# A change to a kernel

A Trainium2 kernel in raw Bass. Each change is traced through the code before it is run; then its result is given, and at the end why.

## The inputs

The reference program's inputs, by name, type and shape:

~~~text
x: float32 [8, 256, 256]
ctx_512: float32 [8, 1601, 64]
L0_xattn_Wq: float32 [2048, 256]
L0_xattn_w_kc_q: float32 [16, 128, 192]
L0_xattn_w_kc_kv: float32 [16, 128, 64]
L0_xattn_W_qr: float32 [16, 192, 64]
L0_xattn_W_kr: float32 [16, 64, 64]
L0_xattn_Wo: float32 [256, 2048]
L0_ffn_W_r: float32 [256, 1]
L0_ffn_b_r: float32 [1]
L0_ffn_W1: float32 [256, 1024]
L0_ffn_b1: float32 [1024]
L0_ffn_W2: float32 [1024, 256]
L0_ffn_b2: float32 [256]
L0_ffn_position_ids: int32 [4, 512]
L0_ffn_cache_position: int32 [512]
L1_xattn_Wq: float32 [256, 256]
L1_xattn_Wkv_expand: float32 [512, 64]
L1_xattn_Wout: float32 [256, 256]
L1_ffn_Wg: float32 [256, 8]
L1_ffn_W1: float32 [8, 256, 352]
L1_ffn_W3: float32 [8, 256, 352]
L1_ffn_W2: float32 [8, 352, 256]
L1_ffn_sw1: float32 [256, 352]
L1_ffn_sw3: float32 [256, 352]
L1_ffn_sw2: float32 [352, 256]
~~~

## The kernel

This version passes the check below. Parts that the changes do not touch are left out, as marked.

~~~python
from contextlib import ExitStack
import numpy as np
import concourse.bass as bass
from concourse import mybir
ALU = mybir.AluOpType
ACT = mybir.ActivationFunctionType
F32 = mybir.dt.float32
F16 = mybir.dt.float16
BF16 = mybir.dt.bfloat16
U32 = mybir.dt.uint32
AX = mybir.AxisListType
P = 128
BF_NP = mybir.dt.np(BF16)
B, S, D = 8, 256, 256
L = 1601
ST = S // P
NT = B * ST
DK = D // P
H0, K0, DC, DCQ, R0 = 16, 128, 64, 192, 64
LT = -(-L // P)
# ... lines 21 to 26 stand in the diff
SHIFT_ROWS = 16
SHIFT_MUL = 1.0 / (SHIFT_ONE * SHIFT_ROWS)
LN_1024 = float(np.log(1024.0))
LIVE = []
def new_semaphore(nc, name):
    LIVE.append(nc.alloc_semaphore(name))
    return LIVE[-1]
def clear_semaphores(nc):
    nc.all_engine_barrier()
    nc.clear_and_free_semaphores(list(LIVE))
# ... lines 37 to 45 left out
def rstd_refined(nc, link, rstd, root, agg, tmp):
# ... lines 47 to 49 left out
    link(nc.vector.scalar_tensor_tensor(out=tmp, in0=var, scalar=EPS, in1=tmp, op0=ALU.add, op1=ALU.mult))
    link(nc.vector.tensor_scalar(tmp, tmp, -0.5, 1.5, ALU.mult, ALU.add))
    link(nc.vector.tensor_tensor(rstd, rstd, tmp, ALU.mult))
def phase_weights(nc, ctx, t, keep):
    def sb(name, shape, dt=F32):
        return ctx.enter_context(nc.sbuf_tensor(name, shape, dt))
    def sem(name):
        return new_semaphore(nc, name)
    wqk = sb("a_wqk", [P, H0 * (D + DCQ)])
    wq = wqk[:, 0:H0 * D].rearrange("p (h d) -> p h d", h=H0)
    wkcq = wqk[:, H0 * D:H0 * (D + DCQ)].rearrange("p (h q) -> p h q", h=H0)
    w2p = wqk[:, 0:H0 * DK * DCQ].bitcast(F16).rearrange("p (h t q) -> p h t q", h=H0, t=2)
    wqr = sb("a_wqr", [HALF, H0, 2, R0])
# ... lines 63 to 66 left out
    w2 = sb("a_w2", [P, H0, DK * DCQ])
    rT = sb("a_rT", [R0, H0, DCQ + DC])
    m = sb("a_m", [HALF, H0, 2, DC])
    m2 = w2[0:HALF].rearrange("p h q -> p (h q)")[:, 0:H0 * 4 * DC].rearrange("p (h a b d) -> p h a b d",
# ... lines 71 to 73 left out
    rot = [sb(f"a_rot{i}", [P, LT, DC]) for i in range(2)]
    cosk = sb("a_cosk", [P, LT, DC])
    sink = sb("a_sink", [P, LT, DC])
    kv = keep["kv"]
    junk = sb("a_junk", [P, DK * DCQ])
# ... lines 79 to 105 left out
    in_t, kv_zeroed, rotated, kv_turned, roped = (sem("in_t"), sem("kv_zeroed"), sem("rotated"),
                                                  sem("kv_turned"), sem("roped"))
# ... lines 108 to 114 left out
    with nc.Block() as block:
        @block.sync
        def _(sp):
            for g in range(H0 // 4):
                heads = slice(4 * g, 4 * g + 4)
# ... lines 120 to 129 left out
            def load_context(b):
                sp.dma_start(kv[:, b, 0:LT - 1, :],
                             t["ctx_512"][b, 0:(LT - 1) * P, :].rearrange("(t p) d -> p t d", p=P)
                             ).then_inc(in_k[b], 16)
                sp.dma_start(kv[0:LLAST, b, LT - 1, :], t["ctx_512"][b, (LT - 1) * P:L, :]).then_inc(in_k[b], 16)
# ... lines 135 to 140 left out
            sp.dma_start(t["w2_scr"].rearrange("h p c -> p h c"),
                         wqk[:, 0:H0 * DK * DCQ].rearrange("p (h c) -> p h c", h=H0)).then_inc(stored, 16)
# ... lines 143 to 149 left out
        def _(pool):
            nc.gpsimd.memset(kv[:, :, LT - 1, :], 0.0).then_inc(kv_zeroed, 1)
            pool.wait_ge(in_t, 32)
            h = DC // 2
            for b in range(B):
                r = rot[b % 2]
                pool.wait_ge(in_k[b], 32)
                if b >= 2:
                    pool.wait_ge(roped, b - 1)
# ... lines 159 to 165 left out
                if b < POOL_SUMS:
                    nc.gpsimd.tensor_tensor(kv[:, b], kv[:, b], r[:], ALU.add).then_inc(roped, 1)
        @block.tensor
        def _(pe):
            for h in range(H0):
# ... lines 171 to 174 left out
                for c in range(DK):
                    mm = pe.matmul(psA[h % 4][:, c * DCQ:(c + 1) * DCQ], wq[:, h, c * P:(c + 1) * P],
# ... lines 177 to 182 left out
            for g in range(H0 // 2):
                n = A_RT + g
                pe.wait_ge(a_done, n - 3)
                for u in range(2):
                    h, o = 2 * g + u, u * (DCQ + DC)
                    for e in range(2):
                        pe.transpose(psA[n % 4][0:R0, o + e * HALF:o + (e + 1) * HALF], wqr[:, h, e, :],
                                     ident[0:HALF, 0:HALF])
                    mm = pe.transpose(psA[n % 4][0:R0, o + DCQ:o + DCQ + DC], wkr[:, h, :], ident[0:DC, 0:DC])
# ... lines 192 to 201 left out
            for g in range(N_M):
# ... lines 203 to 206 left out
                for u in range(2):
                    h = 2 * g + u
                    for e in range(2):
                        mm = pe.matmul(psD[n % 4][0:HALF, (2 * u + e) * DC:(2 * u + e + 1) * DC],
                                       rT[:, h, e * HALF:(e + 1) * HALF], rT[:, h, DCQ:DCQ + DC],
# ... lines 212 to 237 left out
        def _(act):
            act.dma_start(x[:], t["x"].rearrange("b (s p) d -> p (b s) d", p=P)).then_inc(in_x, 16)
            act.wait_ge(consts, 3)
            for h in range(H0):
# ... lines 242 to 244 left out
                nc.scalar.activation(junk[:], psA[h % 4][:, 0:DK * DCQ], ACT.Square,
                                     accum_out=norms[:, h:h + 1]).then_inc(norms_ready, 1)
                nc.scalar.activation(w2[:, h, :], psA[h % 4][:, 0:DK * DCQ], ACT.Copy).then_inc(a_done, 1)
# ... lines 248 to 263 left out
            for h in range(H0):
                act.wait_ge(norms_ready, H0 + h)
                nc.scalar.activation(junk[0:HALF, 0:2 * DC], m[:, h, :, :].rearrange("p e d -> p (e d)"),
                                     ACT.Square,
                                     accum_out=norms[0:HALF, H0 + h:H0 + h + 1]).then_inc(norms_ready, 1)
# ... lines 269 to 277 left out
        def _(dve):
# ... lines 279 to 292 left out
            for j in range(NT):
                nc.vector.tensor_scalar(x[:, j, :], x[:, j, :], agg[:, j, 0:1], rstd[:, j:j + 1],
                                        ALU.subtract, ALU.mult).then_inc(xln_ready, 1)
            dve.wait_ge(d_full, 1)
            nc.vector.tensor_scalar(nsum[:, 0:H0], psD[0][:, 0:H0], 1e-30, None, ALU.add).then_inc(d_done, 1)
# ... lines 298 to 303 left out
            def split(h):
                nc.vector.tensor_scalar(w2p[:, h, 0, :], w2[:, h, :], w_scale[:, h:h + 1], None,
                                        ALU.mult).then_inc(w2p_done, 1)
            def split_rest(h):
                dve.wait_ge(w2p_done, H0 + h)
                nc.vector.scalar_tensor_tensor(out=w2p[:, h, 1, :], in0=w2[:, h, :], scalar=w_scale[:, h:h + 1],
                                               in1=w2p[:, h, 0, :], op0=ALU.mult,
                                               op1=ALU.subtract).then_inc(w2p_done, 1)
            for h in range(H0):
                split(h)
            for g in range(N_M):
# ... lines 315 to 318 left out
                nc.vector.tensor_copy(m[:, 2 * g:2 * g + 2, :, :].rearrange("p h e d -> p (h e d)"),
                                      psD[n % 4][0:HALF, 0:4 * DC]).then_inc(d_done, 1)
# ... lines 321 to 330 left out
            link(nc.vector.tensor_scalar(bound[:], bound[:], 4.0 * D, 1e-30, ALU.mult, ALU.add))
# ... lines 332 to 337 left out
            for k in range(2):
                nc.vector.tensor_tensor(
                    m2[:, :, :, k, :], m[:],
                    m_scale[0:HALF, :].unsqueeze(2).unsqueeze(3).broadcast_to([HALF, H0, 2, DC]),
                    ALU.mult).then_inc(m2_ready, 1)
            for g in range(N_XT):
                n = D_XT + g
                dve.wait_ge(xh_done, g + 1)
                nc.vector.tensor_tensor(keep["xl"][:, :, 256 * g:256 * (g + 1)],
                                        psD[n % 4][:].rearrange("p (c s) -> p c s", c=DK),
                                        keep["xh"][:, :, 256 * g:256 * (g + 1)], ALU.subtract).then_inc(d_done, 1)
            for b in range(B):
                if b < POOL_SUMS:
                    dve.wait_ge(roped, b + 1)
                else:
                    dve.wait_ge(kv_turned, b + 1)
                    link(nc.vector.tensor_tensor(kv[:, b], kv[:, b], rot[b % 2][:], ALU.add))
                nc.vector.tensor_reduce(keep["amax"][:, b:b + 1], kv[:, b], AX.XY, ALU.max,
                                        apply_absolute_value=True).then_inc(amax_ready, 1)
            dve.wait_ge(amax_ready, B)
def phase_context(nc, ctx, t, keep):
    def sb(name, shape, dt=F32):
        return ctx.enter_context(nc.sbuf_tensor(name, shape, dt))
    def sem(name):
        return new_semaphore(nc, name)
# ... lines 363 to 367 left out
    ps = [ctx.enter_context(nc.psum_tensor(f"b_ps{i}", [P, 1024], F16)) for i in range(8)]
    in_ident, chain = sem("in_ident"), sem("b_chain")
    aall_ready = sem("aall_ready")
    v_ready, kt_full, k1_done, k2_done = sem("v_ready"), sem("kt_full"), sem("k1_done"), sem("k2_done")
    filled, high_copied = sem("b_filled"), sem("high_copied")
    V, KK1, KK2 = keep["V"], keep["KK1"], keep["KK2"]
    FIRST = 7
    jobs = [(b, lo, hi) for b in range(B) for lo, hi in ((0, FIRST), (FIRST, LT))]
    with nc.Block() as block:
        @block.sync
# ... lines 378 to 384 stand in the diff
        @block.gpsimd
        def _(pool):
            nc.gpsimd.partition_all_reduce(aall[:], amax[:], P, bass.bass_isa.ReduceOp.max
                                           ).then_inc(aall_ready, 1)
            pool.wait_ge(aall_ready, 1)
            nc.gpsimd.memset(KK2[0:2 * SHIFT_ROWS, :], SHIFT_ONE).then_inc(filled, 1)
            pool.wait_ge(filled, 1)
            nc.gpsimd.memset(KK2[2 * SHIFT_ROWS:DC, :], 0.0).then_inc(filled, 1)
            pool.wait_ge(filled, 2)
        @block.vector
        def _(dve):
# ... lines 396 to 400 left out
            def copy_high(b):
                dve.wait_ge(k1_done, 2 * b + 2)
                nc.vector.tensor_copy(KK2[DC:P, b * L:(b + 1) * L], KK1[DC:P, b * L:(b + 1) * L]
# ... lines 404 to 407 left out
            link(nc.vector.tensor_reduce(ktop[:], aall[:], AX.X, ALU.max))
            link(nc.vector.tensor_scalar(ktop[:], ktop[:], 1e-30, 1.0 / QK_TOP, ALU.add, ALU.mult))
# ... lines 410 to 413 left out
            for b in range(B):
                link(nc.vector.tensor_scalar(V[:, b, :, DC:2 * DC], kv[:, b], kscale[:, 0:1], None, ALU.mult))
                nc.vector.scalar_tensor_tensor(out=V[:, b, :, 0:DC], in0=kv[:, b], scalar=kscale[:, 0:1],
                                               in1=V[:, b, :, DC:2 * DC], op0=ALU.mult,
                                               op1=ALU.subtract).then_inc(v_ready, 1)
# ... lines 419 to 422 left out
        def _(pe):
            pe.wait_ge(in_ident, 16)
            for n, (b, lo, hi) in enumerate(jobs):
# ... lines 426 to 428 left out
                for i in range(lo, hi):
                    r = P if i < LT - 1 else LLAST
                    mm = pe.transpose(ps[n % 8][:, (i - lo) * P:(i - lo) * P + r], V[0:r, b, i, 0:2 * DC],
# ... lines 432 to 434 left out
        def _(act):
            act.dma_start(keep["ident16"][:], t["ident16"]).then_inc(in_ident, 16)
            for n, (b, lo, hi) in enumerate(jobs):
                w = min(hi * P, L) - lo * P
                act.wait_ge(kt_full, n + 1)
                if b % 2 == 0:
                    nc.scalar.activation(KK2[DC:P, b * L + lo * P:b * L + lo * P + w], ps[n % 8][DC:P, 0:w],
                                         ACT.Copy).then_inc(k2_done, 1)
                nc.scalar.activation(KK1[:, b * L + lo * P:b * L + lo * P + w], ps[n % 8][:, 0:w],
                                     ACT.Copy).then_inc(k1_done, 1)
def phase_attention0(nc, ctx, t, keep):
    def sb(name, shape, dt=F32):
        return ctx.enter_context(nc.sbuf_tensor(name, shape, dt))
    def sem(name):
        return new_semaphore(nc, name)
    HALF_L = 400
    TAIL = L - 3 * HALF_L
    AHEAD = 4
# ... lines 453 to 473 stand in the diff
    acc = [sb(f"c_acc{i}", [P, ST, W]) for i in range(2)]
    psS = [ctx.enter_context(nc.psum_tensor(f"c_psS{i}", [P, 1024], F32)) for i in range(2)]
# ... lines 476 to 481 stand in the diff
    qh_done, ql_done = sem("qh_done"), sem("ql_done")
# ... lines 483 to 508 stand in the diff
            queue.dma_start(part[:, c0:c1], whole[:, bass.ds(b * L + c0, c1 - c0)]).then_inc(in_kk[g], 16)
    def refill_values(queue, b, g):
        lo, hi = GROUPS[g]
        queue.dma_start(vb[:, lo:hi, :], V[:, bass.ds(b, 1), lo:hi, :].rearrange("p o t w -> p (o t) w")
                     ).then_inc(in_v[g], 16)
    with nc.Block() as block:
# ... lines 515 to 521 stand in the diff
                refill_maxima(sp, 0, half)
            for n in range(AHEAD - 1):
                sp.wait_ge(qb_full, n + 1)
                load_w2(n + 1)
                sp.wait_ge(qk_full, n + 1)
                load_m(n + 1)
            sp.sem_inc(sent[0], 16)
            sp.sem_inc(sent[1], 16)
            def step(n, u, b=None):
                if b is not None and u == 2:
# ... lines 532 to 552 left out
                sp.wait_ge(qk_full, n + 4)
# ... lines 554 to 572 left out
            for u in range(2):
                sp.wait_ge(sent[u], 16 + 16 * (H0 // 2))
            sp.dma_start(keep["wvo"], t["wvo_scr"]).then_inc(keep["in_wvo"], 16)
            sp.dma_start(keep["acc0"].rearrange("p h s w -> p h (s w)"),
                         t["acc_scr"][0:H0].rearrange("h p s w -> p h (s w)")).then_inc(keep["in_acc0"], 16)
            batch_steps(B - 1, 0)
            for u in range(2):
                sp.wait_ge(sent[u], 16 + 16 * (N // 2))
            sp.wait_ge(in_w2, 16 * (N + 4))
            for g in range(4):
# ... lines 583 to 589 stand in the diff
        def _(pe):
            def q_big(n, e, cs=tuple(range(DK))):
# ... lines 592 to 600 stand in the diff
            def q_lat(n):
                pe.wait_ge(rope_added, n + 1)
                pe.wait_ge(in_m, 16 * (n + 1))
                for e in range(2):
                    mm = pe.matmul(psQ[:, 0:S], ms[:, e, :], roped[:, e, :], start=(e == 0), stop=(e == 1))
                mm.then_inc(qk_full, 1)
            def maxima(n, k, slot):
                st, half = divmod(k, 2)
                if k == 0 and not (isinstance(n, int) and n == 0):
                    pe.wait_ge(shift_done, n)
# ... lines 611 to 618 stand in the diff
                    mm = pe.transpose(shiftT[:, st, :], mcol[:, st, :], ident16[:])
                mm.then_inc(shift_full, 1)
            def scores(n, g, slot, part=None):
                lo, hi = GROUPS[g]
                k0, k1 = part or (0, 2 * (hi - lo))
                if k0 == 0:
                    pe.wait_ge(exp_done, 4 * n + g + 1)
                for k in range(k0, k1):
                    one, i = divmod(k, hi - lo)
                    src, mov = ((kk1, q1), (kk2, q2))[one]
                    r = P if lo + i < LT - 1 else LLAST
                    mm = pe.matmul(psS[g % 2][0:r, i * S:(i + 1) * S],
                                   src[:, (lo + i) * P:(lo + i) * P + r], mov[slot][:, :],
                                   start=(one == 0 and i % 2 == 0), stop=(one == 1), skip_group_check=True)
                if k1 == 2 * (hi - lo):
                    mm.then_inc(s_full, 1)
            def values(n, g, part=None):
                lo, hi = GROUPS[g]
                t0, t1 = part or (0, hi - lo)
# ... lines 638 to 646 stand in the diff
                    for st in range(ST):
                        c0 = (i - lo) * S + st * P
                        pe.matmul(psV[:, st * W:(st + 1) * W], high[0:r, c0:c0 + P],
                                  vb[0:r, i, :],
                                  start=(i == 0 and st == 0), stop=False, skip_group_check=True)
                        mm = pe.matmul(psV[:, st * W + DC:(st + 1) * W], rest[g][0:r, c0:c0 + P],
                                       vb[0:r, i, DC:W],
                                       start=False, stop=(i == LT - 1), skip_group_check=True)
                if lo + t1 == hi:
# ... lines 656 to 661 stand in the diff
            for n in range(2):
# ... lines 663 to 669 stand in the diff
                q_big(n + 1, 1)
                for k in range(1, 4 - n):
                    maxima(n, k, n)
                if n == 0:
                    pe.wait_ge(mcol_done, 2)
                    shift(0)
                q_lat(n + 1)
            pe.wait_ge(shift_done, 1)
            for g in range(4):
                pe.wait_ge(in_kk[g], 32)
                pe.wait_ge(in_v[g], 16)
# ... lines 681 to 709 left out
        def _(act):
            def q_high(n, slot):
                act.wait_ge(qk_full, n + 1)
                nc.scalar.activation(q1[slot][:], psQ[:, 0:S], ACT.Copy).then_inc(qh_done, 1)
            def shift_copy(n, slot):
                act.wait_ge(shift_full, n + 1)
                nc.scalar.activation(q2[slot][0:DC, :].rearrange("p (s c) -> p s c", s=ST), shiftT, ACT.Copy).then_inc(shift_done, 1)
            def exp(n, g, slot):
                lo, hi = GROUPS[g]
                r = P if hi < LT else LLAST
                w = (hi - lo) * S
# ... lines 721 to 723 left out
                nc.scalar.activation(prob[g][0:r, 0:w], psS[g % 2][0:r, 0:w], ACT.Exp, bias=keep["ln1024"][0:r, :],
                                     scale=exp_scale[slot][0:r, :]).then_inc(exp_done, 1)
# ... lines 726 to 729 left out
            act.sem_inc(exp_done, 2)
# ... lines 731 to 736 left out
            with act.Fori(0, N // AHEAD) as j:
                for u in range(AHEAD):
# ... lines 739 to 743 left out
                    exp(n + 1, 0, (u + 1) % AHEAD)
                    q_high(n + 3, (u + 3) % AHEAD)
                    act.wait_ge(pv_done, 4 * n + 8)
                    act.wait_ge(sent[u % 2], 16 * (2 * j + u // 2) + 16)
                    nc.scalar.activation(acc[u % 2][:].rearrange("p s w -> p (s w)"), psV[:, 0:ST * W],
                                         ACT.Copy).then_inc(pv_drained, 1)
        @block.vector
        def _(dve):
            def rope(n):
# ... lines 753 to 763 stand in the diff
                nc.vector.tensor_tensor(q2[slot][DC:P, :], psQ[DC:P, 0:S], q1[slot][DC:P, :],
                                        ALU.subtract).then_inc(ql_done, 1)
# ... lines 766 to 772 stand in the diff
            def join(n, slot):
# ... lines 774 to 799 stand in the diff
            rope(0)
            q_low(0, 0)
            for n in range(2):
                reduce_max(n, 0)
                rope(n + 1)
                reduce_max(n, 1)
                reduce_max(n, 2)
                if n == 0:
# ... lines 808 to 849 stand in the diff
        return ctx.enter_context(nc.sbuf_tensor(name, shape, dt))
    def sem(name):
        return new_semaphore(nc, name)
    W = 2 * DC + 1
    G = H0 // 2
    wvo = keep["wvo"]
    ident = sb("d_ident", [P, P])
    acc = [keep["acc0"], sb("d_acc1", [P, H0, ST, W])]
    cs = [sb(f"d_cs{i}", [P, ST, H0, DC]) for i in range(2)]
    rec = sb("d_rec", [P, H0, ST])
# ... lines 860 to 867 left out
    with nc.Block() as block:
        @block.sync
        def _(sp):
            def load(b, u):
                sp.wait_ge(cs_read, b + 1)
                sp.dma_start(acc[u].rearrange("p h s w -> p h (s w)") if u == 0 else
                             acc[u][:].rearrange("p h s w -> p h (s w)"),
                             t["acc_scr"][bass.ds(b * H0, H0)].rearrange("h p s w -> p h (s w)")
# ... lines 876 to 881 left out
        def _(dve):
            def combine(b, u, j):
# ... lines 884 to 886 left out
                nc.vector.tensor_tensor(cs[u][:].rearrange("p s h d -> p h s d"), acc[u][:, :, :, 0:DC],
                                        acc[u][:, :, :, DC:2 * DC], ALU.add).then_inc(chain, 1)
# ... lines 889 to 893 left out
                nc.vector.tensor_tensor(cs[u][:].rearrange("p s h d -> p h s d"),
                                        cs[u][:].rearrange("p s h d -> p h s d"),
                                        rec[:].unsqueeze(3).broadcast_to([P, H0, ST, DC]),
# ... lines 897 to 899 left out
            def add_rows(b):
                for s in range(ST):
                    dve.wait_ge(o_full, 2 * b + s + 3)
                    xt = x[:, bass.ds(2 * b + s, 1), :].rearrange("p o d -> p (o d)")
                    nc.vector.tensor_tensor(xt, xt, psO[s][:, 0:D], ALU.add).then_inc(o_done, 1)
# ... lines 905 to 917 left out
        def _(pe):
# ... lines 919 to 922 left out
            with pe.Fori(0, B // 2) as j:
                for u in range(2):
                    b = 2 * j + u
                    pe.wait_ge(cs_ready, b + 1)
                    for s in range(ST):
                        for half in range(2):
                            pe.wait_ge(t_done, 4 * b + 2 * s + half + 1)
                            for g in range(4):
                                h = 2 * (4 * half + g)
                                mm = pe.transpose(psT[2 * s + half][:, g * P:(g + 1) * P],
                                                  cs[u][:, s, h:h + 2, :].rearrange("p h d -> p (h d)"), ident[:])
                            mm.then_inc(t_full, 1)
                    for s in range(ST):
# ... lines 936 to 942 left out
        def _(act):
# ... lines 944 to 946 left out
            with act.Fori(0, B // 2) as j:
                for u in range(2):
                    b = 2 * j + u
                    for s in range(ST):
                        for half in range(2):
                            act.wait_ge(t_full, 4 * b + 2 * s + half + 9)
                            if half == 0:
                                act.wait_ge(o_full, 2 * b + s + 1)
                            nc.scalar.activation(
                                cT[s][:, 4 * half:4 * half + 4, :].rearrange("p g c -> p (g c)"),
                                psT[2 * s + half][:], ACT.Copy).then_inc(t_done, 1)
class Norm:
    POOL_TILES = 3
    def __init__(self, nc, ctx, t, x, xn, xT, tag, banks):
        def sb(name, shape, dt=F32):
            return ctx.enter_context(nc.sbuf_tensor(tag + name, shape, dt))
        def sem(name):
            return new_semaphore(nc, tag + name)
# ... lines 965 to 982 left out
    def scale_rows(self, compute, j, signal):
        compute.tensor_scalar(self.xn[:, j, :], self.x[:, j, :], self.agg[:, j, 0:1], self.rstd[:, j:j + 1],
                              ALU.subtract, ALU.mult).then_inc(signal, 1)
# ... lines 986 to 1038 left out
def phase_ffn0(nc, ctx, t, x, xn, xT):
    def sb(name, shape, dt=F32):
        return ctx.enter_context(nc.sbuf_tensor("e_" + name, shape, dt))
    def sem(name):
        return new_semaphore(nc, "e_" + name)
# ... lines 1044 to 1054 left out
    rows = sb("rows", [P, NT * P])
# ... lines 1056 to 1060 left out
    slot = sb("slot", [P, NT])
# ... lines 1062 to 1079 left out
    with nc.Block() as block:
# ... lines 1081 to 1098 left out
        def _(dve):
# ... lines 1100 to 1111 left out
            for k in range(NB):
                dve.wait_ge(r_full, k + 1)
                nc.vector.tensor_scalar(rows[:, k * 512:(k + 1) * 512], ps[k][:], br[:, 0:1], None,
                                        ALU.add).then_inc(r_done, 1)
            dve.wait_ge(r_done, NB)
            link(nc.vector.tensor_tensor(diag[:], rows[:].rearrange("p (t q) -> p t q", t=NT),
                                         norm.ident[:].unsqueeze(1).broadcast_to([P, NT, P]), ALU.mult))
            link(nc.vector.tensor_reduce(wcol[:], diag[:], AX.X, ALU.add))
# ... lines 1120 to 1145 left out
            for k in range(SEL_T + 1):
                if k < SEL_T:
                    dve.wait_ge(y_full, k + 1)
                    nc.vector.tensor_tensor(y[:, k, :], ps[k][:, 0:D], b2[:], ALU.add).then_inc(y_done, 1)
                for j in range(max(k - 1, 0) * TPS, k * TPS):
                    dve.wait_ge(b_full, j + 1)
                    nc.vector.scalar_tensor_tensor(out=x[:, j, :], in0=ps[4 + j % 4][:, 0:D],
                                                   scalar=gate[:, j:j + 1], in1=x[:, j, :],
                                                   op0=ALU.mult, op1=ALU.add).then_inc(b_done, 1)
        @block.tensor
        def _(pe):
# ... lines 1157 to 1171 left out
            for b in range(B):
                pe.wait_ge(le_ready, ST * b + ST)
# ... lines 1174 to 1231 left out
NH = P // HD
# ... lines 1233 to 1235 left out
def phase_qkv1(nc, ctx, t, x, xn, xT, qT, kT, v, vm):
    def sb(name, shape, dt=F32):
        return ctx.enter_context(nc.sbuf_tensor("f_" + name, shape, dt))
    def sem(name):
        return new_semaphore(nc, "f_" + name)
# ... lines 1241 to 1347 left out
def phase_attention1(nc, ctx, t, x, qT, kT, v, vm):
    def sb(name, shape, dt=F32):
        return ctx.enter_context(nc.sbuf_tensor("g_" + name, shape, dt))
    def sem(name):
        return new_semaphore(nc, "g_" + name)
# ... lines 1353 to 1360 left out
    prob = [sb(f"prob{i}", [P, 1024]) for i in range(2)]
    pT = [sb(f"pT{i}", [P, 1024]) for i in range(2)]
    mx = [sb(f"mx{i}", [P, NH]) for i in range(2)]
# ... lines 1364 to 1369 left out
    psS = [ctx.enter_context(nc.psum_tensor(f"g_psS{i}", [P, 1024], F32)) for i in range(2)]
# ... lines 1371 to 1376 left out
    mx_done, bias_ready = sem("mx_done"), sem("bias_ready")
    exp_done = sem("exp_done")
# ... lines 1379 to 1392 left out
    with nc.Block() as block:
# ... lines 1394 to 1424 left out
        def _(pe):
            def scores(b_count, k, u):
                (h0, h1), w, st = heads(k)
                hh = k // 3
                slot = psS[k % 2]
# ... lines 1430 to 1442 left out
            def transposes(b, k):
                n = UNITS * b + k
                pe.wait_ge(exp_done, n + 2)
# ... lines 1446 to 1494 left out
            def batch(b, u, first=False):
                for k in range(UNITS):
                    pe.wait_ge(exp_done, UNITS * b + k + 1)
# ... lines 1498 to 1517 left out
        def _(act):
            def exps(b, k):
# ... lines 1520 to 1530 left out
                ins.then_inc(exp_done, 1)
# ... lines 1532 to 1536 left out
            act.sem_inc(exp_done, 1)
# ... lines 1538 to 1551 left out
        def _(dve):
            def maxima(b, k):
# ... lines 1554 to 1557 left out
                nc.vector.tensor_reduce(mx[k % 2][:, 0:nh], psS[k % 2][:].rearrange("p (h k) -> p h k", h=nh),
                                        AX.X, ALU.max).then_inc(mx_done, 1)
# ... lines 1560 to 1567 left out
            def reciprocals(b, hh):
                n = HH * b + hh
                dve.wait_ge(exp_done, UNITS * b + 3 * hh + 4)
                nc.vector.reciprocal(rec[:], sums[:, hh, :]).then_inc(r_chain, 1)
                dve.wait_ge(r_chain, n + 1)
                nc.vector.tensor_copy(recx[:].rearrange("p s h w -> p (s h) w"),
                                      rec[:].unsqueeze(2).broadcast_to([P, ST * NH, HD])).then_inc(r_ready, 1)
# ... lines 1575 to 1579 left out
            def add(b):
                dve.wait_ge(p_full, b + 1)
                rows = x[:, bass.ds(b * ST, ST), :]
                nc.vector.tensor_tensor(rows, rows, psX[:].rearrange("p (s d) -> p s d", s=ST),
                                        ALU.add).then_inc(p_done, 1)
            def queries(b, u):
                nc.vector.tensor_copy(q[u][:], qT[:, :, bass.ds(b * S, S)]).then_inc(q_ready, 1)
# ... lines 1587 to 1621 left out
def phase_moe(nc, ctx, t, x, xn, xT):
    def sb(name, shape, dt=F32):
        return ctx.enter_context(nc.sbuf_tensor("m_" + name, shape, dt))
    def sem(name):
        return new_semaphore(nc, "m_" + name)
# ... lines 1627 to 1657 left out
    slot = sb("slot", [P, NT])
# ... lines 1659 to 1662 left out
    psH = [ctx.enter_context(nc.psum_tensor(f"m_psH{i}", [P, 512], F32)) for i in range(4)]
# ... lines 1664 to 1667 left out
    zeroed, chain, const = sem("zeroed"), sem("chain"), sem("const")
# ... lines 1669 to 1686 left out
    with nc.Block() as block:
        @block.sync
        def _(sp):
# ... lines 1690 to 1696 left out
            sp.wait_ge(zeroed, 1)
# ... lines 1698 to 1732 left out
        def _(pool):
            nc.gpsimd.memset(zero[:], 0.0).then_inc(zeroed, 1)
# ... lines 1735 to 1745 left out
            for j in range(NT):
                nc.gpsimd.indirect_dma_start(
                    out=back[:, j, :], out_offset=None, in_=t["oe_scr"],
                    in_offset=bass.IndirectOffsetOnAxis(ap=g_idx[:, j:j + 1], axis=0),
# ... lines 1750 to 1752 left out
        def _(pe):
            def hidden(n, a1, a3, moving, part):
                for f in ((0,), (1, 2))[part]:
                    f0, fw = FT1[f]
                    slot = psH[f]
                    pe.wait_ge(g_done, FTN * n + f + 1)
                    for k, a in enumerate((a1, a3)):
                        for c in range(DK):
                            mm = pe.matmul(slot[0:fw, k * CAP1:(k + 1) * CAP1], a[:, c, f0:f0 + fw],
                                           moving(c), start=(c == 0), stop=(c == DK - 1))
                    mm.then_inc(h_full, 1)
            def down(n, a2, u):
                for r in range(2):
# ... lines 1766 to 1768 left out
                    for f, (_, fw) in enumerate(FT1):
# ... lines 1770 to 1781 left out
            def shared(n, i, last):
                moving = (lambda c: xT[:, c, i * CAP1:(i + 1) * CAP1] if isinstance(i, int) else
                          xT[:, c, bass.ds(i * CAP1, CAP1)])
# ... lines 1785 to 1807 left out
            for j in range(NT - 1):
                left = NT - 1 - j
                mm = pe.matmul(psR[:, (j + 1) * E1:w], onesb[:],
                               ohb[:, j:j + 1, :].broadcast_to([P, left, E1]),
# ... lines 1812 to 1828 left out
        def _(act):
# ... lines 1830 to 1862 left out
            for k, (n, _) in enumerate(TAILS):
# ... lines 1864 to 1868 left out
        def _(dve):
# ... lines 1870 to 1880 left out
            def add_shared(n, i):
                for r in range(2):
                    dve.wait_ge(y_full, 2 * n + r + 1)
                    row = x[:, bass.ds(2 * i + r, 1), :].rearrange("p o d -> p (o d)")
                    nc.vector.tensor_tensor(row, row, psY[r][:, 0:D], ALU.add).then_inc(y_done, 1)
# ... lines 1886 to 1893 left out
            link(nc.vector.tensor_reduce(top[:], logit[:], AX.X, ALU.max))
            nc.vector.tensor_tensor(ex[:], logit[:], top[:].unsqueeze(2).broadcast_to([P, NT, E1]),
                                    ALU.subtract).then_inc(l_done, 1)
            dve.wait_ge(ex_ready, 1)
            link(nc.vector.tensor_reduce(tot[:], ex[:], AX.X, ALU.add))
            link(nc.vector.tensor_reduce(top[:], ex[:], AX.X, ALU.max))
            link(nc.vector.tensor_tensor(val[:], ex[:], top[:].unsqueeze(2).broadcast_to([P, NT, E1]), ALU.is_ge))
            link(nc.vector.tensor_tensor(val[:], val[:], rank[:].unsqueeze(1).broadcast_to([P, NT, E1]), ALU.mult))
            link(nc.vector.tensor_reduce(pos[:], val[:], AX.X, ALU.max))
            link(nc.vector.tensor_tensor(oh[:], val[:], pos[:].unsqueeze(2).broadcast_to([P, NT, E1]),
# ... lines 1904 to 1907 left out
            link(nc.vector.tensor_tensor(val[:], oh[:], ebase[:].unsqueeze(1).broadcast_to([P, NT, E1]), ALU.mult))
            link(nc.vector.tensor_reduce(ebs[:], val[:], AX.X, ALU.add))
# ... lines 1910 to 1916 left out
            link(nc.vector.tensor_reduce(pos[:], cum[:], AX.X, ALU.add))
            link(nc.vector.tensor_scalar(keepm[:], pos[:], CAP1 + 0.5, None, ALU.is_lt))
            link(nc.vector.scalar_tensor_tensor(out=slot[:], in0=pos[:], scalar=-1.0, in1=ebs[:],
                                                op0=ALU.add, op1=ALU.add))
            link(nc.vector.tensor_tensor(slot[:], slot[:], keepm[:], ALU.mult))
            link(nc.vector.tensor_copy(g_idx[:], slot[:]))
            link(nc.vector.tensor_tensor(gate[:], gate[:], keepm[:], ALU.mult))
            link(nc.vector.tensor_scalar(keepm[:], keepm[:], -OUT_OF_RANGE, OUT_OF_RANGE, ALU.mult, ALU.add))
            link(nc.vector.tensor_tensor(slot[:], slot[:], keepm[:], ALU.add))
            nc.vector.tensor_copy(s_idx[:], slot[:]).then_inc(idx_ready, 1)
# ... lines 1927 to 1936 left out
            def add_own(j0, j1):
                for j in range(j0, j1):
                    nc.vector.scalar_tensor_tensor(out=x[:, j, :], in0=back[:, j, :], scalar=gate[:, j:j + 1],
                                                   in1=x[:, j, :], op0=ALU.mult, op1=ALU.add).then_inc(x_final, 1)
            for k, (n, i) in enumerate(TAILS):
# ... lines 1942 to 1951 left out
SCRATCH = {
    "w2_scr": (H0, P, DK * DCQ),
    "m_scr": (H0, HALF, 4 * DC),
    "wvo_scr": (P, H0 // 2, D),
    "acc_scr": (B * H0, P, ST, 2 * DC + 1),
# ... lines 1957 to 1959 left out
def tables():
# ... lines 1961 to 1964 left out
        return (np.repeat(np.sin(f), 2, axis=1).astype(np.float32),
                np.repeat(np.cos(f), 2, axis=1).astype(np.float32))
    sin_q, cos_q = rope(S, DCQ)
    sin_k, cos_k = rope(L, DC)
    sq, cq = sin_q.T, cos_q.T
    tabs = {
        "tabA": np.concatenate([cq[:HALF], cq[HALF:]], axis=1),
        "tabB": np.concatenate([sq[HALF:], -sq[:HALF]], axis=1),
    }
    sgn = np.concatenate([-sin_k[:, :DC // 2], sin_k[:, DC // 2:]], axis=1)
    for name, tab in (("cosk", cos_k), ("sink", sgn)):
        full = np.zeros((LT * P, DC), np.float32)
        full[:L] = tab
        tabs[name] = full.reshape(LT, P, DC).transpose(1, 0, 2)
    tabs["ident"] = np.eye(P, dtype=np.float32)
    tabs["upper"] = np.triu(np.ones((P, P), np.float32)).astype(BF_NP)
    tabs["iota"] = np.broadcast_to(np.arange(P, dtype=np.float32), (P, P))
    first = np.repeat(np.arange(B, dtype=np.float32) % 2 * CAP - 1.0, ST)
    tabs["cap_base"] = np.broadcast_to(first, (P, NT))
# ... lines 1984 to 1986 left out
    tabs["rank"] = np.broadcast_to(np.arange(E1, 0, -1, dtype=np.float32), (P, E1))
    tabs["ebase"] = np.broadcast_to(np.arange(E1, dtype=np.float32) * CAP1, (P, E1))
    tabs["ident16"] = np.eye(P, dtype=np.float16)
    return {k: np.ascontiguousarray(v) for k, v in tabs.items()}
def build(nc, t):
    LIVE.clear()
    with ExitStack() as whole:
        def sb(ctx, name, shape, dt=F32):
            return ctx.enter_context(nc.sbuf_tensor(name, shape, dt))
        k_unscale = sb(whole, "k_unscale", [P, 1])
        kv = sb(whole, "kv", [P, B * LT * DC])[:]
        n_acc = H0 * ST * (2 * DC + 1)
        acc0 = kv[:, 0:n_acc].rearrange("p (h s w) -> p h s w", h=H0, s=ST)
        wvo = kv[:, n_acc:n_acc + H0 // 2 * D].rearrange("p (g d) -> p g d", g=H0 // 2)
        layer0 = whole.enter_context(ExitStack())
        keep = {
            "qscale": sb(layer0, "qscale", [P, H0]),
            "qk_scale": sb(layer0, "qk_scale", [P, H0]),
# ... lines 2005 to 2009 left out
            **{name: new_semaphore(nc, name) for name in ("in_tab", "in_w2", "in_m", "in_xb")},
            "amax": sb(layer0, "amax", [P, B]),
            "ln1024": sb(layer0, "ln1024", [P, 1]),
            "ident16": sb(layer0, "ident16_sb", [P, P], F16),
            "kv": kv.rearrange("p (b t d) -> p b t d", b=B, t=LT),
            "xh": sb(layer0, "xh", [P, DK, B * S], F16),
            "xl": sb(layer0, "xl", [P, DK, B * S], F16),
        }
        with ExitStack() as ctx:
# ... lines 2019 to 2025 stand in the diff
        keep["KK1"] = sb(layer0, "KK1", [P, B * L], F16)
        keep["KK2"] = sb(layer0, "KK2", [P, B * L], F16)
        with ExitStack() as ctx:
            phase_context(nc, ctx, t, keep)
        with ExitStack() as ctx:
            phase_attention0(nc, ctx, t, keep)
        layer0.close()
        x = sb(whole, "x_rows", [P, NT, D])
        xn = sb(whole, "xn_rows", [P, NT, D])
        xT = sb(whole, "xT_rows", [P, DK, B * S])
# ... lines 2036 to 2040 left out
        with ExitStack() as layer1:
# ... lines 2042 to 2044 left out
            vm = [sb(layer1, f"vm{i}", [P, ST * HH, NH * VROW]) for i in range(2)]
# ... lines 2046 to 2072 left out
~~~

## The check

Each version is built for the chip and then run in the instruction-level simulator with its race detector on. The run must end, and the outputs must be finite and agree with the reference within bounds. A version can fail by a data race, a semaphore race, a deadlock, NaN or inf, wrong values, a read of memory that it has not written, or a refusal by the build. The simulator fills memory that was never written with NaN and refuses most reads of bytes that still belong to an earlier tile. The race detector takes semaphore waits and drains, with what follows from them, as order. Queue order serves between TensorE's matmuls and transposes, except in the row-tile case below; on another engine it does not order a compute instruction's write after an earlier compute instruction's read, whatever the distance. It also counts as data races, when nothing orders them, two engines on one PSUM bank and 32-partition quadrant, reads included; two matmuls from different row tiles of one tiling mode into one bank and quadrant; and two Pool instructions in which different Q7 cores both read or both write the same 16 partitions, the cores being counted from each operand's start partition. A wait on an engine's compute instruction covers its earlier compute instructions. Most reads of SBUF or PSUM bytes last written under another tensor's name are refused, padding included.

## Change 1, to the kernel above

~~~diff
--- before.py
+++ after.py
@@ -21,6 +21,7 @@
 LLAST = L - (LT - 1) * P
 HALF = DCQ // 2
 EPS = 1e-5
+W2_PAD = 16
 QK_TOP = 2.0 ** 14
 W_TOP = 2.0 ** 12
 SHIFT_ONE = 2.0 ** 15
@@ -378,7 +379,7 @@
         def _(sp):
             for i, part in enumerate((keep["xh"], keep["xl"])):
                 sp.dma_start(keep["xb"][:, i], part[:, :, 0:S]).then_inc(keep["in_xb"], 16)
-            sp.dma_start(keep["w2s"][:], t["w2_scr"][0]).then_inc(keep["in_w2"], 16)
+            sp.dma_start(keep["w2s"][:, 0:DK * DCQ], t["w2_scr"][0]).then_inc(keep["in_w2"], 16)
             sp.dma_start(keep["ms"][:], t["m_scr"][0].rearrange("p (a b) -> p a b", a=2)).then_inc(keep["in_m"], 16)
             sp.dma_start(keep["tabA"][:], t["tabA"]).then_inc(keep["in_tab"], 16)
             sp.dma_start(keep["tabB"][:], t["tabB"]).then_inc(keep["in_tab"], 16)
@@ -453,21 +454,18 @@
     V, KK1, KK2, xh, xl = keep["V"], keep["KK1"], keep["KK2"], keep["xh"], keep["xl"]
     kk1 = sb("c_kk1", [P, L], F16)
     kk2 = sb("c_kk2", [P, L], F16)
-    kkm = [sb(f"c_kkm{i}", [P, 2 * TAIL], F16) for i in range(2)]
+    kkm = [sb(f"c_kkm{i}", [P, TAIL], F16) for i in range(2)]
     vb = sb("c_vb", [P, LT, 2 * DC + 1], F16)
     ident16 = keep["ident16"]
     tabA, tabB, w2s, ms, xb = (keep[name] for name in ("tabA", "tabB", "w2s", "ms", "xb"))
     in_tab, in_w2, in_m, in_xb = (keep[name] for name in ("in_tab", "in_w2", "in_m", "in_xb"))
-    w2p = w2s[:].bitcast(F16).rearrange("p (t c) -> p t c", t=2)
-    ropeA = sb("c_ropeA", [HALF, 2, S])
+    w2p = w2s[:].bitcast(F16)
     ropeB = sb("c_ropeB", [HALF, 2, S])
     roped = sb("c_roped", [HALF, 2, S])
     q1 = [sb(f"c_q1_{i}", [P, S], F16) for i in range(AHEAD)]
     q2 = [sb(f"c_q2_{i}", [P, S], F16) for i in range(AHEAD)]
     prob = [sb(f"c_prob{i}", [P, 4 * S if i < 3 else S]) for i in range(4)]
     rest = [sb(f"c_rest{i}", [P, 4 * S if i < 3 else S], F16) for i in range(4)]
-    mxp = sb("c_mxp", [P, ST, 2])
-    mx = sb("c_mx", [P, ST])
     mcol = sb("c_mcol", [P, ST, DC], F16)
     exp_scale = [sb(f"c_exp_scale{i}", [P, 1]) for i in range(AHEAD)]
     W = 2 * DC + 1
@@ -476,6 +474,8 @@
     psM = ctx.enter_context(nc.psum_tensor("c_psM", [P, 2, 512], F32))
     psQ = ctx.enter_context(nc.psum_tensor("c_psQ", [P, 512], F32))
     psV = ctx.enter_context(nc.psum_tensor("c_psV", [P, 512], F32))
+    mxp = psV[:, 2 * W + 6:2 * W + 6 + 2 * ST].rearrange("p (s h) -> p s h", s=ST)
+    mx = psV[:, 2 * W + 6 + 2 * ST:2 * W + 6 + 3 * ST]
     shiftT = psM[0:DC, :, HALF_L:HALF_L + DC].bitcast(F16)
     qb_full, rope_done, qk_full = sem("qb_full"), sem("rope_done"), sem("qk_full")
     rope_added = sem("rope_added")
@@ -483,26 +483,26 @@
     mx_full, mx_done, mx_joined, mcol_done = sem("mx_full"), sem("mx_done"), sem("mx_joined"), sem("mcol_done")
     shift_full, shift_done = sem("shift_full"), sem("shift_done")
     s_full, exp_done = sem("s_full"), sem("exp_done")
-    rest_dve, rest_pool = sem("rest_dve"), sem("rest_pool")
+    rest_done = sem("rest_done")
     pv_done = sem("pv_done")
     pv_drained = sem("pv_drained")
     sent = [sem(f"sent{i}") for i in range(2)]
-    zeroed = sem("c_zeroed")
+    zeroed, pad_zeroed = sem("c_zeroed"), sem("pad_zeroed")
     in_kk = [sem(f"in_kk{g}") for g in range(4)]
     in_v = [sem(f"in_v{g}") for g in range(4)]
     in_kkm = [sem(f"in_kkm{i}") for i in range(2)]
     N = B * H0
     GROUPS = [(0, 4), (4, 8), (8, 12), (12, 13)]
     CHUNKS = [((0, HALF_L), (HALF_L, HALF_L)), ((L - 2 * TAIL, TAIL), (L - TAIL, TAIL))]
-    POOL_COLS = 704
     def head(n):
         return n % H0
     def refill_x(queue, b):
         for i, part in enumerate((xh, xl)):
             queue.dma_start(xb[:, i], part[:, :, bass.ds(b * S, S)]).then_inc(in_xb, 16)
     def refill_maxima(queue, b, half):
-        c0, w = CHUNKS[half][0][0], 2 * CHUNKS[half][0][1]
-        queue.dma_start(kkm[half][:, 0:w], KK1[:, bass.ds(b * L + c0, w)]).then_inc(in_kkm[half], 16)
+        for i, (c0, w) in enumerate(CHUNKS[half]):
+            queue.dma_start(kkm[half][i * DC:(i + 1) * DC, 0:w],
+                            KK1[DC:P, bass.ds(b * L + c0, w)]).then_inc(in_kkm[half], 16)
     def refill_scores(queue, b, g):
         c0, c1 = GROUPS[g][0] * P, min(GROUPS[g][1] * P, L)
         for part, whole in ((kk1, KK1), (kk2, KK2)):
@@ -515,7 +515,7 @@
         @block.sync
         def _(sp):
             def load_w2(n):
-                sp.dma_start(w2s[:], t["w2_scr"][head(n)]).then_inc(in_w2, 16)
+                sp.dma_start(w2s[:, 0:DK * DCQ], t["w2_scr"][head(n)]).then_inc(in_w2, 16)
             def load_m(n):
                 sp.dma_start(ms[:], t["m_scr"][head(n)].rearrange("p (a b) -> p a b", a=2)).then_inc(in_m, 16)
             for half in range(2):
@@ -583,7 +583,7 @@
                 sp.wait_ge(in_kk[g], 32 * (B + 1))
                 sp.wait_ge(in_v[g], 16 * (B + 1))
             for half in range(2):
-                sp.wait_ge(in_kkm[half], 16 * (B + 1))
+                sp.wait_ge(in_kkm[half], 32 * (B + 1))
             sp.wait_ge(in_xb, 32 * (B + 1))
             sp.wait_ge(in_m, 16 * (N + 4))
         @block.tensor
@@ -592,9 +592,10 @@
                 if e == 0 and cs[0] == 0:
                     pe.wait_ge(in_w2, 16 * (n + 1))
                 for c in cs:
-                    cols = slice(c * DCQ + e * HALF, c * DCQ + (e + 1) * HALF)
+                    c0 = c * DCQ + e * HALF
                     for i, (w, x) in enumerate(((0, 0), (0, 1), (1, 0))):
-                        mm = pe.matmul(psQ[0:HALF, e * S:(e + 1) * S], w2p[:, w, cols], xb[:, x, c, :],
+                        mm = pe.matmul(psQ[:, e * S:(e + 1) * S],
+                                       w2p[:, w * DK * DCQ + c0:w * DK * DCQ + c0 + P], xb[:, x, c, :],
                                        start=(c == 0 and i == 0), stop=(c == DK - 1 and i == 2))
                 if e == 1 and cs[-1] == DK - 1:
                     mm.then_inc(qb_full, 1)
@@ -611,8 +612,9 @@
                 if not (isinstance(n, int) and n == 0 and k == 0):
                     pe.wait_ge(mx_done, 4 * n + k)
                 for i, (c0, w) in enumerate(CHUNKS[half]):
-                    mm = pe.matmul(psM[:, i, 0:w], q1[slot][:, st * P:(st + 1) * P],
-                                   kkm[half][:, i * w:(i + 1) * w], start=True, stop=True)
+                    rows = slice(i * DC, (i + 1) * DC)
+                    mm = pe.matmul(psM[:, i, 0:w], q1[slot][rows, st * P:(st + 1) * P],
+                                   kkm[half][rows, 0:w], start=True, stop=True)
                 mm.then_inc(mx_full, 1)
             def shift(n):
                 for st in range(ST):
@@ -638,9 +640,7 @@
                 if g == 0:
                     pe.wait_ge(pv_drained, n + 1)
                 if t0 == 0:
-                    if g < 3:
-                        pe.wait_ge(rest_pool, 3 * n + g + 1)
-                    pe.wait_ge(rest_dve, 4 * n + g + 1)
+                    pe.wait_ge(rest_done, 4 * n + g + 1)
                 high = prob[g][:].bitcast(BF16).rearrange("p (c t) -> p c t", t=2)[:, :, 1]
                 for i in range(lo + t0, lo + t1):
                     r = P if i < LT - 1 else LLAST
@@ -656,6 +656,7 @@
                     mm.then_inc(pv_done, 1)
             pe.sem_inc(pv_done, 4)
             pe.wait_ge(in_xb, 32)
+            pe.wait_ge(pad_zeroed, 1)
             q_big(0, 0)
             q_big(0, 1)
             q_lat(0)
@@ -663,7 +664,7 @@
                 pe.wait_ge(qh_done, n + 1)
                 if n == 0:
                     for i in range(2):
-                        pe.wait_ge(in_kkm[i], 16)
+                        pe.wait_ge(in_kkm[i], 32)
                 maxima(n, 0, n)
                 pe.wait_ge(ql_done, n + 1)
                 q_big(n + 1, 0)
@@ -753,11 +754,14 @@
                 dve.wait_ge(qb_full, n + 1)
                 if not isinstance(n, int) or n > 0:
                     dve.wait_ge(qk_full, n)
-                nc.vector.tensor_tensor(ropeA[:].rearrange("p e s -> p (e s)"), psQ[0:HALF, :], tabA[:],
-                                        ALU.mult).then_inc(rope_done, 1)
                 for e in range(2):
                     nc.vector.tensor_tensor(ropeB[:, 1 - e, :], psQ[0:HALF, e * S:(e + 1) * S],
                                             tabB[:, e * S:(e + 1) * S], ALU.mult).then_inc(rope_done, 1)
+                dve.wait_ge(rope_done, 3 * n + 2)
+                nc.vector.tensor_tensor(psQ[0:HALF, :], psQ[0:HALF, :], tabA[:], ALU.mult).then_inc(rope_done, 1)
+                dve.wait_ge(rope_done, 3 * n + 3)
+                nc.vector.tensor_tensor(roped[:].rearrange("p e s -> p (e s)"), psQ[0:HALF, :],
+                                        ropeB[:].rearrange("p e s -> p (e s)"), ALU.add).then_inc(rope_added, 1)
             def q_low(n, slot):
                 dve.wait_ge(qh_done, n + 1)
                 dve.wait_ge(in_xb, 32 * ((n + 1) // H0) + 32)
@@ -766,7 +770,7 @@
             def reduce_max(n, k):
                 st, half = divmod(k, 2)
                 dve.wait_ge(mx_full, 4 * n + k + 1)
-                dve.wait_ge(in_kkm[(k + 1) % 2], 16 * ((n + (k + 1) // 4) // H0) + 16)
+                dve.wait_ge(in_kkm[(k + 1) % 2], 32 * ((n + (k + 1) // 4) // H0) + 32)
                 w = CHUNKS[half][0][1]
                 nc.vector.tensor_reduce(mxp[:, st, half:half + 1], psM[:, :, 0:w], AX.XY,
                                         ALU.max).then_inc(mx_done, 1)
@@ -774,26 +778,18 @@
                 dve.wait_ge(mx_done, 4 * n + 4)
                 nc.vector.tensor_scalar(exp_scale[slot][:], keep["qk_scale"][:, bass.ds(head(n), 1)], 1.0, None,
                                         ALU.mult).then_inc(mx_joined, 1)
-                nc.vector.tensor_reduce(mx[:], mxp[:], AX.X, ALU.max).then_inc(mx_joined, 1)
+                nc.vector.tensor_reduce(mx, mxp, AX.X, ALU.max).then_inc(mx_joined, 1)
                 dve.wait_ge(mx_joined, 2 * n + 2)
                 if not isinstance(n, int) or n > 0:
                     dve.wait_ge(shift_full, n)
-                m = mx[:].unsqueeze(2).broadcast_to([P, ST, SHIFT_ROWS])
+                m = mx.unsqueeze(2).broadcast_to([P, ST, SHIFT_ROWS])
                 nc.vector.tensor_scalar(mcol[:, :, 0:SHIFT_ROWS], m, -SHIFT_MUL, None,
                                         ALU.mult).then_inc(mcol_done, 1)
                 dve.wait_ge(mcol_done, 2 * n + 1)
                 nc.vector.scalar_tensor_tensor(out=mcol[:, :, SHIFT_ROWS:2 * SHIFT_ROWS], in0=m,
                                                scalar=-SHIFT_MUL, in1=mcol[:, :, 0:SHIFT_ROWS],
                                                op0=ALU.mult, op1=ALU.subtract).then_inc(mcol_done, 1)
-            def rest_of(n, g):
-                lo, hi = GROUPS[g]
-                r = P if hi < LT else LLAST
-                c0, c1 = (POOL_COLS if g < 3 else 0), (hi - lo) * S
-                dve.wait_ge(exp_done, 4 * n + g + 3)
-                dve.wait_ge(in_v[g], 16 * (n // H0) + 16)
-                high = prob[g][:].bitcast(BF16).rearrange("p (c t) -> p c t", t=2)[:, :, 1]
-                nc.vector.tensor_tensor(rest[g][0:r, c0:c1], prob[g][0:r, c0:c1], high[0:r, c0:c1],
-                                        ALU.subtract).then_inc(rest_dve, 1)
+            nc.vector.memset(w2s[:, DK * DCQ:], 0.0).then_inc(pad_zeroed, 1)
             nc.vector.memset(mcol[:], 0.0).then_inc(zeroed, 1)
             dve.wait_ge(zeroed, 1)
             dve.wait_ge(in_tab, 32)
@@ -808,42 +804,32 @@
                     reduce_max(0, 3)
                     join(0, 0)
                 q_low(n + 1, n + 1)
-            rest_of(0, 0)
             with dve.Fori(0, N // AHEAD) as j:
                 for u in range(AHEAD):
                     n = AHEAD * j + u
                     reduce_max(n + 1, 3)
                     join(n + 1, (u + 1) % AHEAD)
-                    rest_of(n, 1)
-                    rest_of(n, 2)
                     rope(n + 3)
-                    reduce_max(n + 2, 0)
-                    rest_of(n, 3)
-                    reduce_max(n + 2, 1)
-                    rest_of(n + 1, 0)
-                    reduce_max(n + 2, 2)
+                    for k in range(3):
+                        reduce_max(n + 2, k)
                     q_low(n + 3, (u + 3) % AHEAD)
         @block.gpsimd
         def _(pool):
-            def rope_sum(n):
-                pool.wait_ge(rope_done, 3 * n + 3)
-                if not isinstance(n, int) or n > 0:
-                    pool.wait_ge(qk_full, n)
-                nc.gpsimd.tensor_tensor(roped[:], ropeA[:], ropeB[:], ALU.add).then_inc(rope_added, 1)
             def rest_of(n, g):
+                lo, hi = GROUPS[g]
+                r, w = P if hi < LT else LLAST, (hi - lo) * S
                 pool.wait_ge(exp_done, 4 * n + g + 3)
+                pool.wait_ge(in_v[g], 16 * (n // H0) + 16)
                 high = prob[g][:].bitcast(BF16).rearrange("p (c t) -> p c t", t=2)[:, :, 1]
-                nc.gpsimd.tensor_tensor(rest[g][:, 0:POOL_COLS], prob[g][:, 0:POOL_COLS],
-                                        high[:, 0:POOL_COLS], ALU.subtract).then_inc(rest_pool, 1)
-            for n in range(3):
-                rope_sum(n)
+                nc.gpsimd.tensor_tensor(rest[g][0:r, 0:w], prob[g][0:r, 0:w], high[0:r, 0:w],
+                                        ALU.subtract).then_inc(rest_done, 1)
             rest_of(0, 0)
             with pool.Fori(0, N // AHEAD) as j:
                 for u in range(AHEAD):
                     n = AHEAD * j + u
                     rest_of(n, 1)
                     rest_of(n, 2)
-                    rope_sum(n + 3)
+                    rest_of(n, 3)
                     rest_of(n + 1, 0)
 def phase_project0(nc, ctx, t, keep, x):
     def sb(name, shape, dt=F32):
@@ -2019,7 +2005,7 @@
             phase_weights(nc, ctx, t, keep)
         keep["tabA"] = sb(layer0, "c_tabA", [HALF, 2 * S])
         keep["tabB"] = sb(layer0, "c_tabB", [HALF, 2 * S])
-        keep["w2s"] = sb(layer0, "c_w2s", [P, DK * DCQ])
+        keep["w2s"] = sb(layer0, "c_w2s", [P, DK * DCQ + W2_PAD])
         keep["ms"] = sb(layer0, "c_ms", [HALF, 2, P])
         keep["xb"] = sb(layer0, "c_xb", [P, 2, DK, S], F16)
         keep["V"] = sb(layer0, "V", [P, B, LT, 2 * DC + 1], F16)
~~~

### Trace

1. Hunks in order.
- `W2_PAD = 16`; `w2s` becomes `[P, 400]` fp32; both loads fill columns 0:384.
- `kkm` becomes `[P, TAIL]`; `w2p` is a flat F16 view; `ropeA` and the SBUF `mxp`, `mx` go.
- `mxp`, `mx` become views of `psV`, a PSUM tensor `[P, 512]` fp32.
- `rest_done` replaces `rest_dve` and `rest_pool`; `pad_zeroed` is new.
- `refill_maxima` issues two DMAs into partition halves; `in_kkm` waits double.
- `q_big` writes 128 partitions of `psQ`; `maxima` uses row slices `0:64` and `64:128`.
- `values` waits on `rest_done`; PE waits on `pad_zeroed`.
- `rope` multiplies `psQ` in place and forms `roped` on VectorE.
- `join` and `reduce_max` use the PSUM views.
- VectorE loses `rest_of`; GpSimd does all of it and loses `rope_sum`.

2. Padded `w2s`. Is the widened stationary read in bounds and written? The view has 800 halves. The last read is w=1, c=1, e=1: 384 + 192 + 96 = 672, plus 128 = 800, exactly the end. Halves 768:800 are fp32 columns 384:400, written by `nc.vector.memset(w2s[:, DK * DCQ:], 0.0).then_inc(pad_zeroed, 1)`. `pe.wait_ge(pad_zeroed, 1)` precedes `q_big(0, 0)`. The DMAs stop at column 384, so the pad stays zero. The memset target is newly allocated space, written under the name `c_w2s`.

3. `q_big` on 128 partitions. Output partitions 0:96 come from the first 96 stationary columns, as before. Partitions 96:128 get finite extra products. `start` is set at c == 0, i == 0 for each e, and the e=0 group is complete in the prologue before e=1 starts. `rope` reads only `psQ[0:HALF]`. Does the extra write hit unread data of `q_lat`, which fills `psQ[:, 0:S]`? `pe.wait_ge(ql_done, n + 1)` precedes `q_big(n + 1, 0)`, and `q_low` waits on `qh_done`, so both readers have finished. The loop's PE lines 681 to 709 are left out.

4. `kkm` and `in_kkm`. TAIL = 1601 − 1200 = 401. Half 0 loads keys 0:400 into partitions 0:64 and 400:800 into 64:128; half 1 loads 799:1200 and 1200:1601. Widths 400 and 401 fit `[P, 401]`. Each call adds 32. The PE wait is 32, the final wait is 32·9 = 288, and `reduce_max(15, 3)` waits 32·1 + 32 = 64, twice the old 32. A wait for 32 needs both DMAs in full. The row tiles write `psM[:, 0]` and `psM[:, 1]`, each 512 fp32, so two different banks: no row-tile conflict. The contraction drops from 128 to 64 rows, which alters only the maximum used as a shift; whether that stays in range depends on the layout of `ms`, which is left out.

5. New `rope`. `rope_done` still gains 3 per head: two `ropeB` products, then the in-place product. For n=0 the waits are 2 and 3; for n=5, 17 and 18. The wait at 3n+2 orders the in-place write after both reads of `psQ`. Each instruction has one PSUM tensor as input and writes fp32; the in-place one reads and writes the same pattern. `roped` is rewritten after `dve.wait_ge(qk_full, n)`, the wait that `rope_sum` held. `q_lat` waits `rope_added >= n + 1`, now raised by VectorE's last `psQ` read. `ropeB` of head n+1 is overwritten after `qk_full >= n + 1`, which follows from `rope_added`. These edges hold.

6. GpSimd `rest_of`. Operands `prob`, `high`, `rest` are all SBUF and start at partition 0. The order is (0,0), then (n,1), (n,2), (n,3), (n+1,0), so (n,g) is increment 4n+g+1, matching `pe.wait_ge(rest_done, 4 * n + g + 1)`. The waits on `exp_done` and `in_v[g]` move along. For g=3, r = LLAST = 65 and w = 256. The removed VectorE `rest_of` took the waits `exp_done` and `in_v[g]` out of the VectorE queue; step 8 uses that.

7. Position of `mxp` and `mx`. W = 129, so 2W + 6 = 264. `mxp` is columns 264:268 and `mx` is 268:270. `values` writes columns 0:258 of `psV`, and ScalarE reads `psV[:, 0:ST * W]`. The bytes are disjoint. `psV` is 512 fp32 = 2 KiB per partition, one bank, and all accesses span 128 partitions. The Trainium skill ("PSUM — Partial Sum Buffer") states that two engines on one bank and quadrant collide even at disjoint columns, reads included, and the check counts this as a data race. A `start=True` matmul clears bits only, so the data of `mxp` would survive; ordering is the open question.

8. Is VectorE's use of the `psV` bank ordered against `values`? In the prologue VectorE writes `mxp` in `reduce_max(0, 0..3)`, `join(0, 0)` and `reduce_max(1, 0..2)`, before any `values`; PE waits on `mx_done` and `mcol_done` cover most of these. In trip j=0, u=0 VectorE runs `reduce_max(1, 3)`, `join(1, 1)`, `rope(3)`, `reduce_max(2, 0..2)`, `q_low(3, 3)`. Its waits are `mx_full`, `in_kkm`, `mx_done`, `mx_joined`, `shift_full`, `mcol_done`, `qb_full`, `qk_full`, `rope_done`, `qh_done`, `in_xb`. None is `pv_done` or `pv_drained`. The waits printed in `values` are `pv_drained` and `rest_done`; neither comes from VectorE now.
An indirect order exists only partly. `reduce_max(n, k)` waits on `mx_full`, so it follows the PE instructions issued before `maxima(n, k)`. PE instructions issued after it are held back only at the next `pe.wait_ge(mx_done, 4 * n + k)`, inside the next `maxima`. Any `values` matmul between two `maxima` calls is therefore unordered against the write to `mxp`. After `maxima(1, 3)`, VectorE touches the bank in `reduce_max(1, 3)` and three more times in `join`, and PE is tied to that only by `mcol_done` before `shift`. The PE loop order is left out; the `part` argument of `values` shows that it is issued in pieces among the other work.

9. The ScalarE drain is printed in full. It reads the bank after `pv_done >= 4n + 8` and `sent`, then raises `pv_drained`. For n=0 it follows `q_high(3, 3)`, which follows `qk_full >= 4`, hence `rope(3)`. VectorE's next steps after `rope(3)` are `reduce_max(2, 0..2)`, which write `mxp`, and on the next trip `reduce_max(2, 3)` and `join(2, 2)`. No VectorE line waits on `pv_drained`, and the drain has no wait on `mx_done`. Only a chain of other waits, likely through PE, could separate them, and it would have to bracket every one of four reductions and the join for all 128 heads. The old semaphores had no such duty, since `mxp` lay in SBUF, and the diff adds only `pad_zeroed` and `rest_done`.

10. Space: SBUF shrinks, as `ropeA` and half of `kkm` go; PSUM has no new tensor.

11. Weighing. The pad, `in_kkm` counts, `rope` chain and `rest_done` counts close. The placement of `mxp` and `mx` in the `psV` bank puts VectorE on a bank that TensorE accumulates into and ScalarE drains, with no wait between them. The detector judges by order, not timing, so this should be reported in the first loop trip, before outputs are compared. A numerical effect of the 64-row maximum ranks below it, and a build refusal is a smaller possibility. The forecast is a data race as a PSUM bank conflict on `c_psV`.

Verdict before the run: it fails with a data race (chance of passing: 6 in 100).

### Result

The version failed with a data race.

~~~text
PsumBankConflict: PSUM bank conflict (core 0): PE WRITE(c_psV) and the earlier DVE WRITE(c_psV) both use PSUM bank 7, partitions 0-31, and nothing orders them: the earlier instruction is DVE instruction #192 and engine PE is only synchronized with DVE instructions through #191.
Prior Instruction I-2565 : DVE TensorReduce wait:S[in_kkm1]>=32 out=[dt.float32@c_psV_set+266:[[512, 128], [1, 1]]] in=[dt.float32@c_psM_set:[[1024, 128], [512, 2], [1, 400]]] op=AluOpType.max axis=AxisListType.XY  update:S[mx_done]++1
Current Instruction I-1702 :  PE Matmult wait:S[rest_done]>=R[PE_tmp_1699] out=[dt.float32@c_psV_set:[[512, 128], [1, 129]]] in=[dt.float16@c_vb_set:[[1677, 128], [1, 129]], dt.bfloat16@c_prob0_set+1:[[2048, 128], [2, 128]]] start_tensor_calc=True stop_tensor_calc=False tile_size=(128, 128) tile_position=(0, 0) 
~~~

## Trying a fix

Steps 7 and 8 found it. Column 266 is `mxp[:, 1, 0]`, written by `reduce_max(1, 2)`, DVE #192; the PE matmul is `values` with `prob0`. Added waits would also have to bracket `join` and ScalarE's drain, so both maxima buffers return to SBUF.

~~~diff
--- before.py
+++ after.py
@@ -475,6 +475,6 @@
     psQ = ctx.enter_context(nc.psum_tensor("c_psQ", [P, 512], F32))
     psV = ctx.enter_context(nc.psum_tensor("c_psV", [P, 512], F32))
-    mxp = psV[:, 2 * W + 6:2 * W + 6 + 2 * ST].rearrange("p (s h) -> p s h", s=ST)
-    mx = psV[:, 2 * W + 6 + 2 * ST:2 * W + 6 + 3 * ST]
+    mxp = sb("c_mxp", [P, ST, 2])[:]
+    mx = sb("c_mx", [P, ST])[:]
     shiftT = psM[0:DC, :, HALF_L:HALF_L + DC].bitcast(F16)
     qb_full, rope_done, qk_full = sem("qb_full"), sem("rope_done"), sem("qk_full")
~~~

With both buffers in SBUF, VectorE leaves the `psV` bank to `values` and ScalarE's drain. They need 24 bytes per partition, before padding, while `ropeA` and the halved `kkm` freed 3650. The remaining risk is a fault hidden by this early stop: an order that VectorE's removed `exp_done` waits supplied, or wrong values from the 64-row maximum. The printed chains cover both likely cases, so a pass is favoured. Chance of passing: 80 in 100.

The patched version passed the check.

The pass confirms the order fault and that the buffers fit; the patched version was not run on a chip. This cures it: VectorE no longer touches that bank. It gives up the two buffers' move into PSUM. The forecast's "freed 3650" should read 3652: 2048 for `ropeA`, 1604 for `kkm`. "The printed chains cover both likely cases" also rests on the left-out PE loop and the left-out way into `m_scr`.

## Why change 1 failed

The rule is that of the Trainium skill ("PSUM — Partial Sum Buffer"): accesses of two engines to one bank and quadrant must be ordered, even at disjoint columns. Before the change both buffers lay in SBUF, so `psV` was left to PE and ScalarE, which `pv_done` and `pv_drained` order.

By the skill page, an overlap of the two reported writes on a chip raises `PSUM_COLLISION` and mostly drops the VectorE write; this was not run.

The trace in hindsight. Steps 7 and 8 decided it. Step 8 is false four times. `join(0, 0)` reads `mxp` and writes `mx`; it does not write `mxp`. "Held back only at the next" `mx_done`: for `reduce_max(0, 3)` the printed `pe.wait_ge(mcol_done, 2)` comes before `maxima(1, 0)`, so "any `values` matmul between two `maxima` calls" is too broad. "Before any `values`": nothing orders `reduce_max(1, 2)` before `values`, and it is the reported write. "Only by `mcol_done`": `maxima(2, 0)` waits `mx_done >= 8`, and `q_lat(3)` waits `rope_added >= 4`, raised after `join(1, 1)`. For the same reason "with no wait between them" in step 11 is too broad: `mx_done` and `mcol_done` order some of the pairs. Steps 3, 8 and 9 rested on the left-out PE loop, step 4 on the `ms` layout, which is partly printed: both `k` writes of `m2` store the same product, and the way from `m2` to `m_scr` is left out. Step 9's pair, ScalarE drain against VectorE, went unreported; the patched version lacks it, as VectorE leaves `psV`. Its pass settles, in the simulator, the 64-row maximum and the build doubt.

To carry over. When data moves into spare columns of a PSUM bank, list every engine that touches that bank in the same 32-partition quadrants, and find what orders each pair of accesses by two engines, reads included. Include the last prologue access against the first loop access.
